# A change to a kernel

A Trainium2 kernel in raw Bass. Each change is traced through the code before it is run; then its result is given, and at the end why.

## The inputs

The reference program's inputs, by name, type and shape:

~~~text
x: float32 [8, 256, 512]
ctx_2048: float32 [8, 256, 512]
mask_BxS2_bk0: bool [8, 256]
L0_attn_q_weight: float32 [512, 512]
L0_attn_k_weight: float32 [512, 512]
L0_attn_v_weight: float32 [512, 512]
L0_attn_o_weight: float32 [512, 512]
L0_attn_q_bias: float32 [512]
L0_attn_k_bias: float32 [512]
L0_attn_v_bias: float32 [512]
L0_attn_o_bias: float32 [512]
L0_ffn_Wg: float32 [1408, 512]
L0_ffn_Wu: float32 [1408, 512]
L0_ffn_Wd: float32 [512, 1408]
L0_ffn_Wr: float32 [8, 512]
L0_ffn_Ag: float32 [8, 16, 512]
L0_ffn_Bg: float32 [8, 1408, 16]
L0_ffn_Au: float32 [8, 16, 512]
L0_ffn_Bu: float32 [8, 1408, 16]
L0_ffn_Ad: float32 [8, 16, 1408]
L0_ffn_Bd: float32 [8, 512, 16]
L1_attn_Wq: float32 [512, 512]
L1_attn_bq: float32 [512]
L1_attn_Wk: float32 [512, 512]
L1_attn_bk: float32 [512]
L1_attn_Wv: float32 [512, 512]
L1_attn_bv: float32 [512]
L1_attn_Wo: float32 [512, 512]
L1_attn_bo: float32 [512]
L1_xattn_ssm_kernel: float32 [32, 512]
L1_xattn_D: float32 [32]
L1_ffn_w1: float32 [2048, 512]
L1_ffn_b1: float32 [2048]
L1_ffn_ln_g: float32 [2048]
L1_ffn_ln_b: float32 [2048]
L1_ffn_w2: float32 [512, 2048]
L1_ffn_b2: float32 [512]
~~~

## The kernel

This version passes the check below. Parts that the changes do not touch are left out, as marked.

~~~python
from contextlib import ExitStack
import numpy as np
import concourse.bass as bass
from concourse import mybir
F32 = mybir.dt.float32
F32R = mybir.dt.float32r
BF16 = mybir.dt.bfloat16
ALU = mybir.AluOpType
ACT = mybir.ActivationFunctionType
AX = mybir.AxisListType
P = 128
B, T, D = 8, 256, 512
N = B * T
KT = D // P
CHUNK = 64
# ... lines 16 to 21 left out
HEADS0, HD0 = 32, 16
GROUPS1, HD1 = 8, 64
DFF, FT = 1408, 11
E_, R_ = 8, 16
INNER, IT = 2048, 16
SH, SD = 32, 8
TB = T // P
class Chain:
    def __init__(self, engine, sem, i=None, per=0):
        self.engine, self.sem, self.i, self.per, self.n = engine, sem, i, per, 0
    def step(self, instruction):
        instruction.then_inc(self.sem, 1)
        self.n += 1
        self.engine.wait_ge(self.sem, self.n if self.i is None else self.i * self.per + self.n)
# ... lines 36 to 48 left out
def attention0_prepare(nc, io, sem, keep):
# ... lines 50 to 56 left out
    with ExitStack() as ctx:
# ... lines 58 to 88 left out
        s_ = {n: sem(f"a0_{n}") for n in names}
# ... lines 90 to 94 left out
        with nc.Block() as block:
# ... lines 96 to 111 left out
            def _(pool):
# ... lines 113 to 118 left out
                for w in range(2):
                    src = turned_rows(beta[:, w, :, :].rearrange("a k p -> a (k p)"))
                    dst = order[:, w, :].rearrange("a (h e d j) -> a h e d j", h=2, e=2, d=HD0)
                    for h in range(2):
                        pool.tensor_copy(dst[:, h], src[:, h]).then_inc(s_["beta_turned"], 1)
# ... lines 124 to 129 left out
            def _(dve):
                ch = Chain(dve, s_["steps"])
                def weight_scales(first):
                    for w in (first, first + 1):
                        dve.wait_ge(got_w[w], 16 * ROWS_IN[w])
                        dve.tensor_reduce(big[:, w * KT:(w + 1) * KT], natural[:, w, :, :], AX.X, ALU.max,
                                          apply_absolute_value=True).then_inc(s_["steps"], 1)
                    ch.n += 2
                    dve.wait_ge(s_["steps"], ch.n)
# ... lines 139 to 152 left out
                dve.memset(keep["ks"][0][32:64, :, :].bitcast(F32), 1.0).then_inc(s_["consts"], 1)
                ch.step(dve.memset(pow2[:, :], 2.0 ** -(DECOMP - 1)))
                for k in range(KT):
                    dve.wait_ge(got_x[k], 16)
                    dve.tensor_reduce(columns(mx, k), chunked(xf, k), AX.X, ALU.max).then_inc(s_["steps"], 1)
                    dve.tensor_reduce(columns(mn, k), chunked(xf, k), AX.X, ALU.min).then_inc(s_["steps"], 1)
                    ch.n += 2
                dve.wait_ge(s_["steps"], ch.n)
# ... lines 161 to 264 left out
            def _(act):
                def lift(w):
# ... lines 267 to 269 left out
                    for o in range(KT):
                        last = act.activation(lifted[:, w % 2, o, :], natural[:, w, o, :], ACT.Identity, bias=offset[:, 0:1],
                                              scale=big[:, w * KT + o:w * KT + o + 1])
# ... lines 273 to 278 left out
                def take_lifted(w):
                    for k in range(KT):
                        n = w * KT + k
                        act.wait_ge(s_["turn_done"], n + 1)
                        act.activation(keep["wt"][:, w, k, :], turned[n % 2][:, :], ACT.Identity, bias=offset[:, 1:2]
# ... lines 284 to 287 left out
                def rounded(k):
                    act.wait_ge(s_["mul_ready"], k + 1)
                    act.activation(xf[:, k, :], xf[:, k, :], ACT.Identity, bias=offset[:, 0:1]).then_inc(s_["round_ready"], 1)
# ... lines 291 to 293 left out
                act.activation(pdiag[:, :], keep["ident"][0:NC, 0:NC], ACT.Copy, scale=peak[:, :]).then_inc(s_["pdiag_ready"], 1)
# ... lines 295 to 311 left out
def attention0_core(nc, io, sem, keep):
    HALF = HEADS0 // 2
    SLOTS = HALF // 2
    NS = 2 * B
    RING = 3
# ... lines 317 to 323 left out
    for s in STEPS:
        for j in range(SLOTS):
# ... lines 326 to 344 left out
    with ExitStack() as ctx:
# ... lines 346 to 348 left out
        hi = mk.sb("a1_hi", [P, 2, 2, F2, T], F32R)
        lo = mk.sb("a1_lo", [P, 2, 2, F2, T], F32R)
        qs = [mk.sb(f"a1_qs{n}", [P, 2 * SLOTS, T], F32R) for n in range(2)]
        ks, vv = keep["ks"], keep["vv"]
# ... lines 353 to 357 left out
        ctxt = mk.sb("a1_ctxt", [P, D])
        ring = [mk.ps(f"a1_ring{n}", [P, 512]) for n in range(RING)]
        sT = [mk.ps(f"a1_sT{n}", [P, 2, TB, T]) for n in range(2)]
        pav = mk.ps("a1_pav", [P, 2, T])
        ring_done, ring_read = sem("a1_ring_done"), sem("a1_ring_read")
        y_added, hi_done, lo_done = sem("a1_y_added"), sem("a1_hi_done"), sem("a1_lo_done")
        stack_in = [sem(f"a1_stack_in{n}") for n in range(4)]
        max_in = [sem(f"a1_max_in{n}") for n in range(4)]
        sT_done, exp_done, av_done = sem("a1_sT_done"), sem("a1_exp_done"), sem("a1_av_done")
        v_turned, back_turned, turn_read = sem("a1_v_turned"), sem("a1_back_turned"), sem("a1_turn_read")
        tok_steps = sem("a1_tok_steps")
        def y_order(s, w):
            n = 0
            for x in STEPS:
                for kind, y_s in ((0, x + 4), (1, x + 4), (2, x + 2)):
                    if real(y_s):
                        n += 1
                        if (kind, y_s) == (w, s):
                            return n
        with nc.Block() as block:
            @block.sync
            def _(sp):
                for s in STEPS:
                    m = s + 1
                    if real(m):
                        sp.wait_ge(ring_read, ring_at["max", m] + 1)
                        for e in range(2):
                            sp.dma_start(qs[m // 2 % 2][e * 64 + 48:e * 64 + 49, m % 2 * SLOTS:(m % 2 + 1) * SLOTS, :].bitcast(F32),
                                         negmax[e * SLOTS:(e + 1) * SLOTS, m % 2, :].bitcast(F32)).then_inc(max_in[m % 4], 16)
                    a = s + 4
# ... lines 388 to 402 stand in the diff
                    b, f0 = s // 2, s % 2 * F2
                    pool.wait_ge(ring_read, ring_at["qkv"[w], s] + 1)
                    yv = y[:, w, :, :].rearrange("p f (c t) -> p f c t", t=CHUNK)
                    cb = keep["cb"][:, w, f0:f0 + F2, b * CB_:(b + 1) * CB_]
                    pool.tensor_tensor(yv, yv, cb.unsqueeze(3).broadcast_to([P, F2, CB_, CHUNK]), ALU.add
                                       ).then_inc(y_added, 1)
                def low(s, w):
                    pool.wait_ge(hi_done, 2 * s + w + 1)
                    if w == 0 and s >= 2:
                        pool.wait_ge(stack_in[(s - 2) % 4], 16 * 12 * ((s - 2) // 4 + 1))
                    pool.tensor_tensor(lo[:, s % 2, w, :, :], y[:, w, :, :], hi[:, s % 2, w, :, :], ALU.subtract
                                       ).then_inc(lo_done, 1)
                for s in STEPS:
                    if real(s + 4):
                        add(s + 4, 0)
                        add(s + 4, 1)
                        low(s + 4, 0)
                        low(s + 4, 1)
                    if real(s + 2):
                        add(s + 2, 2)
            @block.scalar
            def _(act):
                def high(s, w):
                    act.wait_ge(y_added, y_order(s, w))
                    if w == 0 and s >= 2:
                        act.wait_ge(stack_in[(s - 2) % 4], 16 * 12 * ((s - 2) // 4 + 1))
                    act.activation(hi[:, s % 2, w, :, :], y[:, w, :, :], ACT.Copy).then_inc(hi_done, 1)
                def gather(s, half):
                    act.wait_ge(av_done, 4 * s + 2 * half + 2)
                    g = s % 2 * 4 + half * 2
                    act.activation(av[:, s // 2 % 2, g:g + 2, :], pav[:, :, :], ACT.Copy).then_inc(turn_read, 1)
                for s in STEPS:
                    for j in range(SLOTS):
                        if real(s):
                            n = s * SLOTS + j
# ... lines 438 to 440 left out
                            act.activation(prob[:, n % 4, :, :, :], sT[n % 2][:, :, :, :], ACT.Exp).then_inc(exp_done, 1)
                        if j == 1 and real(s - 1):
                            gather(s - 1, 1)
                        if j == 2 and real(s + 1):
                            act.wait_ge(v_turned, s + 2)
                            act.activation(vv[:, (s + 1) % 2, :, :, 0:HD0],
                                           pav[:, :, :].rearrange("p n (h d) -> p n h d", d=HD0), ACT.Copy).then_inc(turn_read, 1)
# ... lines 448 to 457 left out
            def _(dve):
                def scale(s, w):
# ... lines 460 to 462 left out
                    if s >= 1:
                        if w < 2:
                            dve.wait_ge(lo_done, 2 * (s - 1) + w + 1)
# ... lines 466 to 471 left out
                def extremes(s):
                    dve.wait_ge(turn_read, turn_at["back", s] + 1)
                    src = keep["cf"][:, :, (s - 2) * P:(s - 1) * P].rearrange("p k (c t) -> p k c t", t=CHUNK)
                    chunks = slice((s - 2) * TB, (s - 1) * TB)
                    dve.tensor_reduce(keep["mx"][:, :, chunks], src, AX.X, ALU.max)
                    dve.tensor_reduce(keep["mn"][:, :, chunks], src, AX.X, ALU.min)
                for s in STEPS:
                    for j in range(SLOTS):
                        if real(s + 2):
                            for e in range(2):
                                n = ring_at["s", s + 2, j, e]
                                dve.wait_ge(ring_done, n + 1)
                                dve.tensor_reduce(rowmax[:, s % 2, :, e * SLOTS + j],
                                                  ring[n % RING][:, :].rearrange("p (q t) -> p q t", t=T),
                                                  AX.X, ALU.max, negate=True).then_inc(ring_read, 1)
                        if j < 2 and real(s + 4):
                            scale(s + 4, j)
# ... lines 489 to 495 left out
                        if j in (3, 4) and ends(s):
# ... lines 497 to 500 left out
                            src = ring[n % RING][:, :].rearrange("p (h d) -> p h d", d=32)
                            dve.reciprocal(rinv[:, j - 3, :], src[:, :, HD0]).then_inc(tok_steps, 1)
                            dve.wait_ge(tok_steps, 2 * (s - 2) + j - 2)
                            dve.tensor_tensor(ctxt[:, (j - 3) * 256:(j - 2) * 256].rearrange("p (h d) -> p h d", d=HD0),
                                              src[:, :, 0:HD0], spread(rinv[:, j - 3, :], HD0), ALU.mult).then_inc(ring_read, 1)
                        if j == 5 and real(s + 2):
                            scale(s + 2, 2)
# ... lines 508 to 511 left out
            def _(pe):
# ... lines 513 to 525 left out
                def values(s, g):
                    pe.wait_ge(exp_done, s * SLOTS + 2 * g + 2)
# ... lines 528 to 533 left out
                    for t in range(TB):
                        for h in range(4):
                            pair = s * SLOTS + 2 * g + h // 2
# ... lines 537 to 539 left out
                for s in STEPS:
                    for j in range(SLOTS):
                        if real(s):
                            par, pair, n = s // 2 % 2, s % 2 * SLOTS + j, s * SLOTS + j
                            if j == 0:
                                pe.wait_ge(max_in[s % 4], 32 * (s // 4 + 1))
                            if n >= 2:
                                pe.wait_ge(exp_done, n - 1)
                            for t in range(TB):
                                for e in range(2):
                                    rows = slice(e * 64, e * 64 + 49)
                                    last = pe.matmul(sT[n % 2][:, e, t, :], ks[par][rows, pair, t * P:(t + 1) * P],
                                                     qs[par][rows, pair, :], start=True, stop=True)
                            last.then_inc(sT_done, 1)
                        if real(s + 2):
                            par, pair = (s + 2) // 2 % 2, s % 2 * SLOTS + j
                            if j == 0:
                                pe.wait_ge(stack_in[(s + 2) % 4], 16 * 12 * ((s + 2) // 4 + 1))
                            dst = [claim(ring_at["s", s + 2, j, e]) for e in range(2)]
                            for q in range(TB):
                                for e in range(2):
                                    rows = slice(e * 64, e * 64 + 48)
                                    last = pe.matmul(dst[e][:, q * T:(q + 1) * T], qs[par][rows, pair, q * P:(q + 1) * P],
                                                     ks[par][rows, pair, :], start=True, stop=True)
                                    if q == TB - 1:
# ... lines 565 to 567 left out
                        if j == 2 and real(s + 1):
                            m = s + 1
                            dst = claim(ring_at["max", m])
                            pe.wait_ge(ring_read, ring_at["s", m, SLOTS - 1, 1] + 1)
# ... lines 572 to 606 left out
def moments(dve, ch, r, stats, var_ready):
# ... lines 608 to 610 left out
    dve.tensor_scalar(stats[:, 8:9], stats[:, 7:8], EPS, None, ALU.add).then_inc(var_ready, 1)
def inverse_roots(pool, stats, n, var_ready, at, root_ready, keep):
    pool.wait_ge(var_ready, at)
    pool.tensor_tensor(stats[:, n, 9:10], stats[:, n, 8:9], keep["neghalf"][:, :], ALU.pow).then_inc(root_ready, 1)
CT, RAW, EARLY = 3, 5, 3
HALF_FF = DFF // 2
AD_CUT = ((0, 6), (6, FT))
PIECES = ([("a", w, 0) for w in range(2)] + [("t", 0, c) for c in range(2)] + [("g", k, c) for k in range(KT) for c in range(2)]
          + [("u", k, c) for k in range(KT) for c in range(2)])
def row_of(rows, n):
    return rows[0][:, n, :] if n < EARLY * TB else rows[1][:, n - EARLY * TB, :]
def batch_of(rows, b):
    return rows[0][:, b * TB:(b + 1) * TB, :] if b < EARLY else rows[1][:, (b - EARLY) * TB:(b - EARLY + 1) * TB, :]
def load_context(sp, io, ct, cf, b, landed):
    sp.dma_start(ct[:, b % CT, :, :], io["ctx"][b * T:(b + 1) * T, :].rearrange("(n p) f -> p n f", p=P)).then_inc(landed, 16)
    sp.dma_start(cf[:, b % CT, :, :], io["ctxFM"].rearrange("(k p) t -> p k t", p=P)[:, :, b * T:(b + 1) * T]).then_inc(landed, 16)
# ... lines 627 to 630 left out
def load_weights(sp, io, raw, n, landed):
    kind, a, c = PIECES[n]
    dst = staged_piece(raw, n)
    if kind in "gu":
        src = io["WgT" if kind == "g" else "WuT"][a * P:(a + 1) * P, c * HALF_FF:(c + 1) * HALF_FF]
    elif kind == "a":
        src, dst = io["AuT" if a else "AgT"].rearrange("(k p) e -> p k e", p=P), dst.rearrange("p (k e) -> p k e", e=E_ * R_)
    else:
        src = io["AdT"].rearrange("(f p) e -> p f e", p=P)[:, AD_CUT[c][0]:AD_CUT[c][1], :]
        dst = dst.rearrange("p (f e) -> p f e", e=E_ * R_)
    sp.dma_start(dst, src).then_inc(landed, 16)
def attention0_finish(nc, io, sem, keep):
    NT = N // P
    RING, RR = 4, 8
# ... lines 645 to 648 left out
    rows = (Maker(nc, first).sb("x_first", [P, EARLY * TB, D], side="right"),
            fix.sb("x_rows1", [P, NT - EARLY * TB, D], side="right"))
# ... lines 651 to 655 left out
    with ExitStack() as ctx:
# ... lines 657 to 684 left out
        stats = mk.sb("a2_stats", [P, NT, 6])
# ... lines 686 to 689 left out
        names = ("got_w", "consts", "diag_made", "rows_done", "rows_read", "sel_made", "steps", "col_ready", "peaks_turned", "pdiag_ready", "peaks_spread",
                 "bias_ready", "inv_ready", "cb_ready", "cbpart_ready", "sub_ready", "mul_ready", "round_ready", "quant_ready", "acc_done",
                 "y_ready", "summed", "mean_ready", "square_ready", "eps_added", "root_steps", "root_ready", "ahead")
        s_ = {n: sem(f"a2_{n}") for n in names}
# ... lines 694 to 696 left out
        def chunks(b):
            return slice(b * CB_, (b + 1) * CB_)
# ... lines 699 to 701 left out
        with nc.Block() as block:
            @block.sync
            def _(sp):
# ... lines 705 to 709 left out
                sp.dma_start(mask8[:, :, :], io["mask"].unsqueeze(0).broadcast_to([P, B, T])).then_inc(s_["ahead"], 16)
# ... lines 711 to 716 left out
            def _(pool):
# ... lines 718 to 723 left out
                for n in range(NT):
# ... lines 725 to 731 left out
                    pool.tensor_tensor(stats[:, n, 5:6], stats[:, n, 1:2], stats[:, n, 4:5], ALU.mult
                                       ).then_inc(s_["root_ready"], 1)
            @block.vector
            def _(dve):
# ... lines 736 to 742 left out
                dve.tensor_tensor(cmp[:, :], mx, cbias[:, :], ALU.subtract).then_inc(s_["bias_ready"], 1)
# ... lines 744 to 763 left out
                def scale(b):
# ... lines 765 to 788 left out
                dve.tensor_tensor(cbpart[:, 1, :], cbrow[:, :], cbpart[:, 0, :], ALU.subtract).then_inc(s_["cbpart_ready"], 1)
# ... lines 790 to 818 left out
            def _(act):
                def diagonal(w, scalar):
                    for o in range(KT):
                        last = act.activation(diag[:, w, o, :], keep["ident"][:, :], ACT.Copy, scale=scalar[:, o:o + 1])
                    last.then_inc(s_["diag_made"], 1)
                def rounded(b):
                    act.wait_ge(s_["mul_ready"], b + 1)
                    act.activation(flat[:, :, chunks(b), :], flat[:, :, chunks(b), :], ACT.Identity, bias=plus[:, :]
# ... lines 827 to 841 left out
                for i in range(B + 2):
                    if i + 2 < B:
                        rounded(i + 2)
                    for q in range(TB):
                        n = (i - 1) * TB + q
                        if 0 <= n < NT:
# ... lines 848 to 850 left out
                            act.activation(junk[:, q, :], row_of(rows, n), ACT.Square, bias=stats[:, n, 1:2],
                                           accum_out=stats[:, n, 2:3]).then_inc(s_["square_ready"], 1)
                    for q in range(TB):
                        n = (i - 2) * TB + q
                        if 0 <= n < NT:
                            act.wait_ge(s_["root_ready"], n + 1)
                            act.activation(row_of(rows, n), row_of(rows, n), ACT.Identity, bias=stats[:, n, 5:6],
                                           scale=stats[:, n, 4:5])
# ... lines 859 to 893 left out
def attention0(nc, io, sem, keep):
    with ExitStack() as ctx:
# ... lines 896 to 902 left out
        with ExitStack() as early:
            mk = Maker(nc, early)
            own.update(ks=[mk.sb(f"a1_ks{n}", [P, HEADS0 // 2, T], F32R) for n in range(2)],
# ... lines 906 to 927 left out
def load_entry(sp, io, entry, e, landed):
    f, n = e % FT, (e - 1) % FT
    sp.dma_start(entry[:, e % 2, 0:P], io["Bg"][:, f * P:(f + 1) * P]).then_inc(landed, 16)
    sp.dma_start(entry[:, e % 2, P:2 * P], io["Bu"][:, f * P:(f + 1) * P]).then_inc(landed, 16)
    sp.dma_start(entry[:, e % 2, 2 * P:], io["WdT"][n * P:(n + 1) * P, :]).then_inc(landed, 16)
def cross_attention(nc, io, sem, keep):
    NT = N // P
    HALF = HALF_FF
    rows, ct, cf, mask8, raw = (keep["rows1"][n] for n in ("rows", "ct", "cf", "mask8", "raw"))
# ... lines 937 to 953 left out
    with keep["rows1"]["held"], ExitStack() as ctx:
        mk = Maker(nc, ctx)
        mask = mk.sb("c_mask", [P, 2, T])
        shut = mk.sb("c_shut", [P, 2, T])
# ... lines 958 to 960 left out
        score = mk.sb("c_score", [P, 2, T])
# ... lines 962 to 966 left out
        stats = mk.sb("c_stats", [P, NT, 10])
        lags = mk.sb("c_lags", [SH, P + D])
        skip = mk.sb("c_skip", [SH, 1])
        pxf = [mk.ps(f"c_pxf{i}", [P, 512]) for i in range(2)]
        psc = [mk.ps(f"c_psc{i}", [P, 512]) for i in range(2)]
# ... lines 972 to 978 stand in the diff
        stored = sem("c_stored")
        piece_in = [sem(f"c_piece_in{u}") for u in range(RAW)]
        def parts(n):
            kind, a, c = PIECES[n]
# ... lines 983 to 987 left out
        with nc.Block() as block:
            @block.sync
            def _(sp):
                def load_x(b):
                    sp.wait_ge(s_["added"], TB * (b - CT + 1))
# ... lines 993 to 1014 left out
            def _(pool):
                pool.wait_ge(s_["got_taps"], 32)
                pool.tensor_tensor(lags[:, P:P + 1], lags[:, P:P + 1], skip[:, :], ALU.add).then_inc(s_["skip_added"], 1)
                for s in range(NT + 5):
# ... lines 1019 to 1024 stand in the diff
                    n = s
                    if n < NT:
                        if n >= 2:
                            pe.wait_ge(s_["xf_ready"], n - 1)
                        for k in range(KT):
                            last = pe.transpose(pxf[n % 2][:, k * P:(k + 1) * P], row_of(rows, n)[:, k * P:(k + 1) * P],
                                                keep["ident"][:, :])
                        last.then_inc(s_["xf_done"], 1)
                    n = s - 1
                    if 0 <= n < NT:
                        pe.wait_ge(s_["xf_ready"], n + 1)
# ... lines 1036 to 1042 stand in the diff
                        last.then_inc(s_["sc_done"], 1)
                    n = s - 3
                    if 0 <= n < NT:
                        pe.wait_ge(s_["pt_ready"], n + 1)
                        if n >= 2:
                            pe.wait_ge(s_["added"], n - 1)
# ... lines 1049 to 1051 left out
                        last.then_inc(s_["out_done"], 1)
                    n = s - 2
                    if 0 <= n < NT:
                        pe.wait_ge(s_["exp_done"], n + 1)
                        if n >= 2:
                            pe.wait_ge(s_["pt_ready"], n - 1)
# ... lines 1058 to 1060 left out
                        last.then_inc(s_["pt_done"], 1)
            @block.scalar
            def _(act):
                for s in range(NT + 6):
# ... lines 1065 to 1072 left out
                    if 0 <= n < NT:
                        act.wait_ge(s_["max_ready"], n + 1)
                        if n >= 2:
                            act.wait_ge(s_["pt_done"], n - 1)
                        act.activation(prob[:, n % 2, :], score[:, n % 2, :], ACT.Exp, bias=negmax[:, n:n + 1],
                                       accum_out=rowsum[:, n:n + 1]).then_inc(s_["exp_done"], 1)
                    n = s - 2
                    if 0 <= n < NT:
                        act.wait_ge(s_["pt_done"], n + 1)
                        if n >= 2:
                            act.wait_ge(s_["out_done"], n - 1)
                        act.activation(probT[:, n % 2, :, :], ppt[n % 2][:, 0:T].rearrange("p (t q) -> p t q", q=P),
                                       ACT.Copy).then_inc(s_["pt_ready"], 1)
                    if s < NT:
                        for n in pieces_of(s):
# ... lines 1088 to 1093 stand in the diff
                        act.dma_start(io["x2"][n * P:(n + 1) * P, :], row_of(rows, n)).then_inc(stored, 16)
                act.wait_ge(stored, 16 * (NT - EARLY * TB))
            @block.vector
            def _(dve):
                ms = Chain(dve, s_["mask_steps"])
                sc = Chain(dve, s_["score_steps"])
                ch = Chain(dve, s_["steps"])
                def make_mask(b):
                    ms.step(dve.tensor_copy(mask[:, b % 2, :], mask8[:, b, :]))
                    dve.tensor_scalar(shut[:, b % 2, :], mask[:, b % 2, :], BLOCKED, -BLOCKED, ALU.mult, ALU.add
                                      ).then_inc(s_["mask_made"], 1)
                    dve.tensor_reduce(valid[:, b:b + 1], mask[:, b % 2, :], AX.X, ALU.max).then_inc(s_["mask_made"], 1)
                make_mask(0)
                for s in range(NT + 5):
                    n = s - 1
                    if 0 <= n < NT:
                        b = n // TB
                        dve.wait_ge(s_["sc_done"], n + 1)
# ... lines 1112 to 1120 stand in the diff
                    if 0 <= n < NT:
                        b, y = n // TB, row_of(rows, n)
                        dve.wait_ge(s_["exp_done"], n + 1)
                        ch.step(dve.reciprocal(factor[:, n:n + 1], rowsum[:, n:n + 1]))
                        ch.step(dve.tensor_tensor(factor[:, n:n + 1], factor[:, n:n + 1], valid[:, b:b + 1], ALU.mult))
                        dve.wait_ge(s_["out_done"], n + 1)
                        dve.scalar_tensor_tensor(y, pout[n % 2][:, :], factor[:, n:n + 1], y, ALU.mult, ALU.add
                                                 ).then_inc(s_["added"], 1)
                        dve.wait_ge(s_["added"], n + 1)
                        moments(dve, ch, y, stats[:, n, :], s_["var_ready"])
# ... lines 1131 to 1142 stand in the diff
                            dve.tensor_tensor(parts(n)[1], staged_piece(raw, n), parts(n)[0], ALU.subtract).then_inc(s_["w_low"], 1)
STAGES.append(cross_attention)
FRONT = 13 * KT * D * 4
def attention1_front(mk, start):
# ... lines 1147 to 1152 left out
def expert_feedforward(nc, io, sem, keep):
    ER = E_ * R_
    SCALING = 2.0
    NS = B * FT
# ... lines 1157 to 1159 left out
    INDEX = {tj: n for n, tj in enumerate(ORDER)}
    PREPARE = ("x0", "x1", "lg", "z0", "z1", "mk0", "mk1", "low")
    MISC = {}
    for step in range(-1, B + 1):
# ... lines 1164 to 1173 left out
    with own["rows"], own["held"], ExitStack() as ctx:
# ... lines 1175 to 1195 left out
        stats = mk.sb("f_stats", [P, TB, 10])
# ... lines 1197 to 1203 left out
        names = ("rank_made", "x_turned", "raw_ready", "hi_ready", "lo_ready", "misc_read", "lg_done",
                 "lg_ready", "exp_ready", "route_steps", "grown_ready", "masks_turned", "masks_ready", "a_done", "low_ready",
                 "lowh_ready", "lowl_ready", "gate_ready", "hid_ready", "hh_ready", "hl_ready", "taken", "down_done",
                 "pout_read", "one_read", "two_read", "tw_steps", "tw_ready", "z_done", "bg_high", "bg_ready", "wd_high", "wd_ready", "entry_split", "tail_steps", "var_ready", "root_ready",
                 "x_ready", "got_next", "got_nw", "got_more", "nw_high", "nw_low", "nx_turned", "nx_high", "nx_low")
        s_ = {n: sem(f"f_{n}") for n in names}
# ... lines 1210 to 1215 left out
        with nc.Block() as block:
            @block.sync
            def _(sp):
                def load_attention(n, dst, landed):
                    sp.dma_start(dst[:, :, :], io["W1" + "qkvo"[n]].rearrange("(k p) o -> p k o", p=P)).then_inc(landed, 16)
# ... lines 1221 to 1233 left out
            def _(pool):
                def x_low(b):
                    pool.wait_ge(s_["hi_ready"], b + 1)
                    pool.tensor_tensor(xlo[b % 2][:, :, :], raw_x, xhi[b % 2][:, :, :], ALU.subtract).then_inc(s_["lo_ready"], 1)
                def low_low(b):
                    pool.wait_ge(s_["lowh_ready"], b + 1)
                    pool.tensor_tensor(lowl[:, b % 2, :, :, :], raw_low, lowh[:, b % 2, :, :, :], ALU.subtract
                                       ).then_inc(s_["lowl_ready"], 1)
                def roots(b):
                    for q in range(TB):
                        inverse_roots(pool, stats, q, s_["var_ready"], b * TB + q + 1, s_["root_ready"], keep)
# ... lines 1245 to 1253 left out
                for n in range(2):
                    for h in range(2):
                        pool.wait_ge(s_["nw_high"], 2 * n + h + 1)
                        part = slice(h * KT // 2, (h + 1) * KT // 2)
                        pool.tensor_tensor(nw[1][:, n, part, :], nstaging[n][:, part, :], nw[0][:, n, part, :],
                                           ALU.subtract).then_inc(s_["nw_low"], 1)
# ... lines 1260 to 1396 left out
            def _(act):
# ... lines 1398 to 1400 left out
                def store_x(b):
                    act.wait_ge(s_["x_ready"], (b + 1) * TB)
# ... lines 1403 to 1451 left out
                def next_high(n, h):
                    act.wait_ge(gu_done[0], NS)
                    act.wait_ge(s_["got_nw"], 32)
                    part = slice(h * KT // 2, (h + 1) * KT // 2)
                    act.activation(nw[0][:, n, part, :], nstaging[n][:, part, :], ACT.Copy).then_inc(s_["nw_high"], 1)
# ... lines 1457 to 1463 left out
                for t in range(NS + 3):
# ... lines 1465 to 1477 left out
                    if t < NS + 2:
                        lo, hi, item = group(t)
# ... lines 1480 to 1482 left out
                        act.activation(hh[:, t % 2, lo:hi, :], hid[:, lo:hi, :], ACT.Copy).then_inc(s_["hh_ready"], 1)
# ... lines 1484 to 1498 left out
                for q in range(TB):
                    act.wait_ge(s_["nx_turned"], q + 1)
                    src = gu[(NS - 3 + q) % 3][:, :, :].rearrange("p w t -> p (w t)").rearrange("p (k t) -> p k t", k=KT)
                    act.activation(nxh[:, :, q * P:(q + 1) * P], src, ACT.Copy).then_inc(s_["nx_high"], 1)
# ... lines 1503 to 1508 left out
            def _(dve):
# ... lines 1510 to 1519 left out
                def route_start(b):
# ... lines 1521 to 1524 left out
                    dve.tensor_tensor(routed(0), routed(0), by_token(peak[:, :]), ALU.subtract).then_inc(s_["lg_ready"], 1)
# ... lines 1526 to 1530 left out
                def route_choose(k):
                    src = 1 + k
# ... lines 1533 to 1565 left out
                def hidden_low(t):
                    lo, hi, _ = group(t)
# ... lines 1568 to 1578 left out
                def expand_low(e):
                    dve.wait_ge(s_["bg_high"], e + 1)
                    dve.tensor_tensor(bg[:, e % BR, 1, :, :], entry[:, e % 2, 0:2 * P].rearrange("p (w c) -> p w c", w=2),
                                      bg[:, e % BR, 0, :, :], ALU.subtract).then_inc(s_["bg_ready"], 1)
# ... lines 1583 to 1608 left out
                def normal(b):
                    for q in range(TB):
                        x = xt[:, b % XT, q, :]
                        dve.wait_ge(s_["root_ready"], b * TB + q + 1)
                        dve.tensor_scalar(x, x, stats[:, q, 6:7], stats[:, q, 9:10], ALU.subtract, ALU.mult
                                          ).then_inc(s_["x_ready"], 1)
                    dve.wait_ge(s_["x_ready"], (b + 1) * TB)
# ... lines 1616 to 1666 left out
                for q in range(TB):
                    dve.wait_ge(s_["nx_high"], q + 1)
                    src = gu[(NS - 3 + q) % 3][:, :, :].rearrange("p w t -> p (w t)").rearrange("p (k t) -> p k t", k=KT)
# ... lines 1670 to 1684 left out
        self.rows = mk.at(rows_at, "x_rows", [P, N // P, D])
# ... lines 1686 to 1700 left out
def attention1(nc, io, sem, keep):
    G = GROUPS1
    PR = G // 2
    RING = 3
# ... lines 1705 to 1723 left out
    for step in STEPS:
# ... lines 1725 to 1727 left out
    with ExitStack() as ctx:
# ... lines 1729 to 1745 left out
        stats = mk.sb("d_stats", [P, B, TB, 8])
# ... lines 1747 to 1758 left out
        s_ = {n: sem(f"d_{n}") for n in names}
# ... lines 1760 to 1764 left out
        with nc.Block() as block:
            @block.sync
            def _(sp):
# ... lines 1768 to 1786 left out
                def store_x(b, q):
                    sp.wait_ge(s_["x_ready"], b * TB + q + 1)
# ... lines 1789 to 1827 left out
            def _(pool):
# ... lines 1829 to 1835 left out
                for step in STEPS:
# ... lines 1837 to 1849 left out
                    for q in range(TB):
                        if real(step + 1):
                            weigh(step + 1, q)
                        if real(b):
                            n = b * TB + q
                            pool.wait_ge(s_["var_ready"], n + 1)
# ... lines 1856 to 1858 left out
                            pool.tensor_tensor(stats[:, b, q, 1:2], stats[:, b, q, 0:1], keep["neghalf"][:, :], ALU.pow
                                               ).then_inc(s_["root_ready"], 1)
# ... lines 1861 to 1864 left out
            def _(pe):
# ... lines 1866 to 1897 left out
                def scores(b, pr):
# ... lines 1899 to 1901 left out
                    if pr >= SETS:
                        pe.wait_ge(s_["exp_done"], 2 * TB * (n - SETS + 1))
# ... lines 1904 to 1916 left out
                def turn_probabilities(b, pr):
                    n = b * PR + pr
                    if pr < SETS:
                        pe.wait_ge(s_["exp_done"], 2 * TB * (b * PR + PR - SETS + pr + 1))
# ... lines 1921 to 1983 left out
            def _(act):
                def split(n):
                    act.activation(w[0][:, n, :, :], staging[n % 2][:, :, :], ACT.Copy).then_inc(s_["w_high"], 1)
                def high_part(b, wi, half):
                    n = ring_at["qk"[wi] + str(half), b]
                    act.wait_ge(s_["ring_done"], n + 1)
                    for f in range(2):
                        o = half * 2 + f
                        act.activation(high[:, b % 2, wi, o, :], ring[n % RING][:, f * T:(f + 1) * T], ACT.Identity,
                                       bias=beta[:, wi, o:o + 1]).then_inc(s_["high_done"], 1)
                def exponentials(b, pr):
                    n = b * PR + pr
                    act.wait_ge(s_["shift_done"], n + 1)
                    for e in range(2):
                        for q in range(TB):
                            act.activation(prob[:, pr, e, q, :], square[pr % SETS][e][:, q, :], ACT.Exp, scale=SCALE,
                                           bias=shift[:, pr, e, q:q + 1], accum_out=total[:, pr, e, q:q + 1]
                                           ).then_inc(s_["exp_done"], 1)
# ... lines 2002 to 2018 left out
                def scale_piece(c):
                    act.wait_ge(s_["winv_ready"], 2)
                    act.wait_ge(got_w[c % 2], 16 * (PIECES // 2 + c // 2 + 1))
                    act.activation(wraw[c % 2], wraw[c % 2], ACT.Identity, scale=winv[:, c // KT:c // KT + 1],
                                   bias=offset[:, 0:1]).then_inc(s_["w_scaled"], 1)
# ... lines 2024 to 2068 left out
            def _(dve):
# ... lines 2070 to 2085 left out
                def feature_low(b, j):
                    n = b * PR + j
                    dve.wait_ge(s_["fh_done"], n + 1)
                    dve.tensor_tensor(fl[:, j, :], pav[:, :], fh[:, j, :], ALU.subtract).then_inc(s_["fl_done"], 1)
# ... lines 2090 to 2097 left out
                def inverse_total(b, pr):
                    n = b * PR + pr
                    dve.wait_ge(s_["exp_done"], 2 * TB * (n + 1))
# ... lines 2101 to 2105 left out
                def residual(b, q):
# ... lines 2107 to 2112 left out
                    dve.bn_aggr(stats[:, b, q, 6:8], stats[:, b, q, 0:6]).then_inc(s_["var_ready"], 1)
                def normal(b, q):
                    x = xt[:, b, q, :]
                    dve.wait_ge(s_["root_ready"], b * TB + q + 1)
                    dve.tensor_scalar(x, x, stats[:, b, q, 6:7], stats[:, b, q, 1:2], ALU.subtract, ALU.mult
                                      ).then_inc(s_["x_ready"], 1)
# ... lines 2119 to 2133 left out
                for step in STEPS:
# ... lines 2135 to 2171 left out
                    if far and step + 2:
                        for q in range(TB):
                            n = ring_at[f"x{q}", step + 2]
                            dve.wait_ge(s_["xh_done"], (step + 1) * TB + q + 1)
                            dve.tensor_tensor(xl[:, :, q * P:(q + 1) * P], ring[n % RING][:, :].rearrange("p (k t) -> p k t", k=KT),
                                              xh[:, :, q * P:(q + 1) * P], ALU.subtract).then_inc(s_["ring_read"], 1)
# ... lines 2178 to 2233 left out
def long_convolution(nc, io, sem, keep):
    NT = N // P
# ... lines 2236 to 2238 left out
    HALF = SD // 2
    COLS = HALF * SD + HALF
    YS = B * COLS
    RING = 4
    QR, ZR = 3, 2
    loads = keep.pop("loads")
    ctr, toep, rows = loads.ctr, loads.toep, loads.rows
# ... lines 2246 to 2250 left out
    with ExitStack() as ctx:
# ... lines 2252 to 2260 left out
        stats = mk.sb("e_stats", [P, NT, 6])
        brow = mk.sb("g_brow", [4, INNER])
        bhigh = mk.sb("g_bhigh", [4, INNER], F32R)
        py = [g["p1"][:, n * 512:(n + 1) * 512] for n in range(RING)]
# ... lines 2265 to 2271 left out
        s_ = {n: sem(f"e_{n}") for n in names}
# ... lines 2273 to 2288 left out
        with nc.Block() as block:
# ... lines 2290 to 2322 left out
            def _(pool):
# ... lines 2324 to 2333 left out
                def root(n):
# ... lines 2335 to 2341 left out
                    pool.tensor_tensor(stats[:, n, 5:6], stats[:, n, 1:2], stats[:, n, 4:5], ALU.mult
                                       ).then_inc(s_["root_ready"], 1)
# ... lines 2344 to 2358 left out
            def _(act):
                def queries(n):
# ... lines 2361 to 2363 left out
                    src = px[:, :].rearrange("p (s i) -> p s i", i=SD)
# ... lines 2365 to 2367 left out
                def widen(n):
# ... lines 2369 to 2372 left out
                    src = ctr[:, n // 2 % 2, :, :, n % 2 * 2 * SD:(n % 2 + 1) * 2 * SD].rearrange(
# ... lines 2374 to 2400 left out
                for n in range(NT):
# ... lines 2402 to 2404 left out
                    if n == 12:
                        act.wait_ge(s_["t_turned"], 2)
                        act.wait_ge(s_["t_consts"], 4)
                        act.activation(g["q1f"][:, 0, :, :], px[:, :].rearrange("p (k t) -> p k t", k=KT), ACT.Identity,
                                       bias=g["minus"][:, :]).then_inc(s_["t_read"], 1)
# ... lines 2410 to 2522 left out
                    dve.tensor_tensor_reduce(x, pz[:, :], x, 1.0, 0.0, ALU.add, ALU.add, stats[:, n, 0:1]).then_inc(s_["added"], 1)
# ... lines 2524 to 2560 left out
def ternary_feedforward(nc, io, sem, keep):
    NT = N // P
# ... lines 2563 to 2584 left out
    with own["held"], ExitStack() as ctx:
# ... lines 2586 to 2593 left out
        stats = mk.sb("g_stats", [P, NT, 10])
# ... lines 2595 to 2601 left out
        s_ = {n: sem(f"g_{n}") for n in names}
# ... lines 2603 to 2605 left out
        with nc.Block() as block:
# ... lines 2607 to 2645 left out
            def _(act):
# ... lines 2647 to 2656 left out
                def quantised(t):
# ... lines 2658 to 2660 left out
                    act.activation(q1f[:, t % 2, :, :], pq1[:, :].rearrange("p (k t) -> p k t", k=KT), ACT.Identity,
                                   bias=minus[:, :]).then_inc(s_["turn_read"], 1)
# ... lines 2663 to 2814 left out
                        dve.scalar_tensor_tensor(x, pout[:, :], row2[:, t, 6:7], x, ALU.mult, ALU.add).then_inc(s_["added"], 1)
# ... lines 2816 to 2869 left out
            def sem(name):
                used.append(nc.alloc_semaphore(name=name))
                return used[-1]
# ... lines 2873 to 2889 left out
~~~

## The check

Each version is built for the chip and then run in the instruction-level simulator with its race detector on. The run must end, and the outputs must be finite and agree with the reference within bounds. A version can fail by a data race, a semaphore race, a deadlock, NaN or inf, wrong values, a read of memory that it has not written, or a refusal by the build. The simulator fills memory that was never written with NaN and refuses most reads of bytes that still belong to an earlier tile. The race detector takes semaphore waits and drains, with what follows from them, as order. Queue order serves between TensorE's matmuls and transposes, except in the row-tile case below; on another engine it does not order a compute instruction's write after an earlier compute instruction's read, whatever the distance. It also counts as data races, when nothing orders them, two engines on one PSUM bank and 32-partition quadrant, reads included; two matmuls from different row tiles of one tiling mode into one bank and quadrant; and two Pool instructions in which different Q7 cores both read or both write the same 16 partitions, the cores being counted from each operand's start partition. A wait on an engine's compute instruction covers its earlier compute instructions. Most reads of SBUF or PSUM bytes last written under another tensor's name are refused, padding included.

## Change 1, to the kernel above

~~~diff
--- before.py
+++ after.py
@@ -388,15 +388,15 @@
                     if real(a):
                         if real(s):
                             sp.wait_ge(sT_done, SLOTS * s + SLOTS)
-                        sp.wait_ge(hi_done, 2 * a + 2)
-                        sp.wait_ge(lo_done, 2 * a + 2)
                         pairs = slice(a % 2 * SLOTS, (a % 2 + 1) * SLOTS)
-                        for r, (kp, qp) in enumerate(((0, 0), (0, 1), (1, 0))):
-                            for e in range(2):
-                                rows = slice(e * 64 + r * HD0, e * 64 + (r + 1) * HD0)
-                                for stack, part, w in ((qs, qp, 0), (ks, kp, 1)):
+                        for w, stack, part, done, places in ((0, qs, hi, hi_done, (0, 2)), (1, ks, hi, hi_done, (0, 1)),
+                                                             (0, qs, lo, lo_done, (1,)), (1, ks, lo, lo_done, (2,))):
+                            sp.wait_ge(done, 2 * a + w + 1)
+                            for r in places:
+                                for e in range(2):
+                                    rows = slice(e * 64 + r * HD0, e * 64 + (r + 1) * HD0)
                                     sp.dma_start(stack[a // 2 % 2][rows, pairs, :].bitcast(F32),
-                                                 (hi, lo)[part][:, a % 2, w, e, :].bitcast(F32)).then_inc(stack_in[a % 4], 16)
+                                                 part[:, a % 2, w, e, :].bitcast(F32)).then_inc(stack_in[a % 4], 16)
             @block.gpsimd
             def _(pool):
                 def add(s, w):
@@ -972,7 +972,7 @@
         ppt = [mk.ps(f"c_ppt{i}", [P, 512]) for i in range(2)]
         pout = [mk.ps(f"c_pout{i}", [P, 512]) for i in range(2)]
         names = ("got_entry", "got_small", "mask_made", "mask_steps", "xf_done", "xf_ready", "sc_done", "score_steps", "max_ready",
-                 "exp_done", "pt_done", "pt_ready", "out_done", "added", "steps", "var_ready", "root_ready", "x_ready",
+                 "exp_done", "pt_done", "pt_ready", "out_done", "added", "steps", "var_ready", "root_ready", "shift_ready", "x_ready",
                  "w_high", "w_low", "got_taps", "skip_added", "taps_out")
         s_ = {n: sem(f"c_{n}") for n in names}
         got_x = [sem(f"c_got_x{u}") for u in range(CT)]
@@ -1019,6 +1019,9 @@
                     n = s - 4
                     if 0 <= n < NT:
                         inverse_roots(pool, stats, n, s_["var_ready"], n + 1, s_["root_ready"], keep)
+                        pool.wait_ge(s_["root_ready"], n + 1)
+                        pool.tensor_scalar(stats[:, n, 8:9], stats[:, n, 6:7], stats[:, n, 9:10], -1.0, ALU.mult, ALU.mult
+                                           ).then_inc(s_["shift_ready"], 1)
             @block.tensor
             def _(pe):
                 for s in range(NT + 3):
@@ -1036,7 +1039,7 @@
                         if n // TB >= CT:
                             pe.wait_ge(got_x[n // TB % CT], 32 * (n // TB // CT))
                         if n >= 2:
-                            pe.wait_ge(s_["score_steps"], 2 * n - 2)
+                            pe.wait_ge(s_["score_steps"], n - 1)
                         for k in range(KT):
                             last = pe.matmul(psc[n % 2][:, 0:T], xf[:, n % 2, k, :], cf[:, n // TB % CT, k, :],
                                              start=(k == 0), stop=(k == KT - 1))
@@ -1088,6 +1091,11 @@
                             if n >= RAW:
                                 act.wait_ge(piece_in[n % RAW], 16 * (n // RAW))
                             act.activation(parts(n)[0], staged_piece(raw, n), ACT.Copy).then_inc(s_["w_high"], 1)
+                    n = s - 4
+                    if 0 <= n < NT:
+                        act.wait_ge(s_["shift_ready"], n + 1)
+                        act.activation(row_of(rows, n), row_of(rows, n), ACT.Identity, bias=stats[:, n, 8:9],
+                                       scale=stats[:, n, 9:10]).then_inc(s_["x_ready"], 1)
                     n = s - 5
                     if EARLY * TB <= n < NT:
                         act.wait_ge(s_["x_ready"], n + 1)
@@ -1112,9 +1120,8 @@
                         if n >= 2:
                             dve.wait_ge(s_["exp_done"], n - 1)
                         dve.wait_ge(s_["mask_made"], 2 * b + 2)
-                        sc.step(dve.scalar_tensor_tensor(score[:, n % 2, :], psc[n % 2][:, 0:T], D ** -0.5, mask[:, b % 2, :],
-                                                         ALU.mult, ALU.mult))
-                        sc.step(dve.tensor_tensor(score[:, n % 2, :], score[:, n % 2, :], shut[:, b % 2, :], ALU.add))
+                        sc.step(dve.scalar_tensor_tensor(score[:, n % 2, :], psc[n % 2][:, 0:T], D ** -0.5, shut[:, b % 2, :],
+                                                         ALU.mult, ALU.add))
                         dve.tensor_reduce(negmax[:, n:n + 1], score[:, n % 2, :], AX.X, ALU.max, negate=True
                                           ).then_inc(s_["max_ready"], 1)
                     n = s - 3
@@ -1131,12 +1138,6 @@
                     n = s - 1
                     if 0 <= n < NT and n % TB == 0 and n // TB + 1 < B:
                         make_mask(n // TB + 1)
-                    n = s - 4
-                    if 0 <= n < NT:
-                        y = row_of(rows, n)
-                        dve.wait_ge(s_["root_ready"], n + 1)
-                        dve.tensor_scalar(y, y, stats[:, n, 6:7], stats[:, n, 9:10], ALU.subtract, ALU.mult
-                                          ).then_inc(s_["x_ready"], 1)
                     if s < NT:
                         for n in pieces_of(s):
                             dve.wait_ge(s_["w_high"], n + 1)
~~~

### Trace

**Step 1, the hunks in order.**
- `attention0_core`, sync queue: the twelve stack copies per `a` are reordered into four groups. Each has its own wait on `hi_done` or `lo_done`. Touched: `hi`, `lo`, `qs`, `ks`, `stack_in`.
- `cross_attention`, `names`: adds `shift_ready`.
- Pool: after `inverse_roots`, waits on `root_ready` and writes `stats[:, n, 8:9]`.
- PE: the `score_steps` wait goes from `2 * n - 2` to `n - 1`, before `psc[n % 2]` is rewritten.
- ACT: new in-place Identity on `row_of(rows, n)`, `n = s - 4`, incrementing `x_ready`.
- DVE: two score steps become one, reading `shut` in place of `mask`.
- DVE: the `n = s - 4` normalisation and its `root_ready` wait are removed.

**Step 2, are the same twelve copies made?** The old triples are (kp, qp) = (0,0), (0,1), (1,0). So `qs` takes hi at r = 0 and 2, lo at r = 1. `ks` takes hi at r = 0 and 1, lo at r = 2. The new tuples are `(0, qs, hi, ..., (0, 2))`, `(1, ks, hi, ..., (0, 1))`, `(0, qs, lo, ..., (1,))`, `(1, ks, lo, ..., (2,))`. They match. The count is 4 + 4 + 2 + 2 = 12, so each `a` still adds 192 and the waits `16 * 12 * (...)` keep their meaning. Sources and destinations keep their slices.

**Step 3, is each source ready?** For a = 0 the waits are `hi_done` 1, 2, then `lo_done` 1, 2. For a = 5 they are 11, 12, 11, 12. `high(s, w)` and `low(s, w)` count `2 * s + w + 1`, the order `low` itself assumes in `pool.wait_ge(hi_done, 2 * s + w + 1)`. Each wait names the instruction that wrote the part being copied. Calls to `high` are in left-out lines, but that printed wait fixes their count.

**Step 4, can `hi` be overwritten while Pool's `low` reads it?** A hi copy no longer waits on `lo_done`. `high(a + 2, 0)` waits for all 192 of `stack_in[a % 4]`, which includes the last copies, issued after `lo_done >= 2a + 2`. So both subtractions are finished. `high(a + 2, 1)` follows that wait on ACT. `low(a + 2, 0)` has the same full wait before rewriting `lo`.

**Step 5, does `stack_in` now mix rounds?** Copies for a = 4 increment `stack_in[0]`, whose round-one waiters are PE, `high(2, 0)` and `low(2, 0)`. At s = 0 the sync queue first waits `sT_done >= SLOTS`, which follows PE's wait on round one. `high(4, 0)` follows `high(2, 0)` on ACT and needs `y_added` from `add(4, 0)`, issued after `low(2, 0)` on Pool. The first copy waits on `high(4, 0)`, so all three waiters have passed. That same `sT_done` wait protects the overwritten `qs` and `ks` pairs. The four waits together equal the old conjunction, so no new cycle arises in this queue.

**Step 6, the Pool shift.** `moments` ends with `stats[:, 8:9]` = `stats[:, 7:8]` + EPS and `var_ready`. Pool reads column 8 for pow, writes column 9, then overwrites column 8. Is that write ordered after pow's read? `pool.wait_ge(s_["root_ready"], n + 1)` waits for pow's completion, and it also orders the read of column 9. DVE's write of column 8 precedes through `var_ready`. Column 6 comes from moments' earlier instructions, which a wait on the later DVE instruction covers; the removed code also used it as mean. Operands are SBUF [P, 1] fp32 from partition 0, so each core serves its own partitions. No PSUM is involved. The value is mean · rstd · −1, so x · rstd + shift equals (x − mean) · rstd. Column 8's old value has no later reader in the printed lines.

**Step 7, the PE threshold.** `sc.step` now runs once per tile, so the count after tile t is t + 1. PE tile 2 rewrites `psc[0]`, last read by tile 0: n − 1 = 1. Tile 7 needs tile 5, count 6, and waits 6. Tile 15 needs tile 13, count 14, and waits 14. The old value would have been too high; the new one is exact, and the step's increment is on the instruction that reads PSUM. Chain counts itself, so `ch` and `ms` are unaffected.

**Step 8, score arithmetic.** `shut` is `mask * BLOCKED - BLOCKED`: 0 when open, −BLOCKED when shut. Open positions are unchanged. Shut ones become scaled score − BLOCKED rather than exactly −BLOCKED. With another position open they vanish after exp if BLOCKED is large; its value is left out. If all are shut, does anything become inf or NaN? The row maximum is subtracted, so the sum is at least 1 and its reciprocal finite, and `valid` = 0 clears the factor. Finite and zero, as before.

**Step 9, mask and score hazards.** `make_mask(b + 1)` rewrites the slot of b − 1 during tile 2b. `shut` was last read by tile 2b − 1's step, which its Chain waited for. `mask` is now read only by the two `mask_made` instructions, covered by `dve.wait_ge(s_["mask_made"], 2 * b + 2)` for b − 1. The reduction after the score step waits through `sc`. `score[n % 2]` is rewritten after `exp_done >= n - 1`, and that exp waited on `max_ready`, so the earlier reduction has read it too. The new instruction has one PSUM and one SBUF tensor input, legal for VectorE.

**Step 10, the row written by ACT.** Earlier accesses to row n are PE's transpose, DVE's residual and DVE's moments. ACT waits `shift_ready >= n + 1`, which follows `var_ready`, after the moments' reads. The residual waited for `out_done`, after the PE transpose. Scale and bias columns 9 and 8 are covered by the same wait: column 9 is an earlier Pool instruction. The store waits `x_ready >= n + 1` explicitly, so the DMA does not depend on ACT queue order. Its increments now all come from ACT, one per tile.

**Step 11, may ACT's new wait deadlock?** Take ACT step 8, tile 4. It needs DVE's tile 4 in step 7, which needs `sc_done` for tile 6 and `out_done` for tile 4. PE makes both in its step 7. The second needs ACT's `pt_ready` for tile 4, from ACT step 6, already passed. PE's transpose of tile 7 needs `xf_ready` 6, tile 5, and the score needs tile 6; that producer's placement is left out. DVE step 7 needs `exp_done` for tiles 4 and 4, which precede ACT's step-6 transpose evacuation. `w_high` waits up to DVE step 6 use ACT steps up to 6. Step 4 is the first trip, for tile 0, with the same distances. The last, tile 15, is ACT step 19 of 22; Pool step 19 and DVE step 18 both exist in their ranges. No printed edge points back to ACT's current step.

**Step 12, the removed DVE block.** Its `root_ready` wait goes with it. DVE's remaining work touches other tiles' stats and pieces of `raw`, so no printed access relied on it. Pool's new wait still consumes that semaphore.

**Step 13, weighing.** No fault follows from the printed lines. The riskiest new access is ACT's in-place write of row n, closed by `act.wait_ge(s_["shift_ready"], n + 1)`. Remaining doubt lies in the unprinted BLOCKED, the placement of `xf_ready` and unseen waiters. The forecast is a pass.

Verdict before the run: it passes the check (chance of passing: 88 in 100).

### Result

The version passed the check. It also gave the right result on a Trainium2 chip.

## Why change 1 passed

A near version was refused by the build:

~~~text
AssertionError: Cannot rearrange SBTensorHandle or PSumTensorHandle across different partitions
  line 929, in attention0: attention0_core(nc, io, sem, own)
  line 379, in attention0_core: @block.sync
  line 404, in _: first_stacks()
  line 389, in first_stacks: src = part[:, 0, w, e, :].rearrange("(d j) t -> d j t", j=SLOTS)
~~~

From that version to this one (the hunks that bear on the fault; 4 others are left out):

~~~diff
--- before.py
+++ after.py
@@ -379,15 +378,4 @@
             @block.sync
             def _(sp):
-                def first_stacks():
-                    for g, landed in enumerate((stack_first, stack_in[0])):
-                        for w, stack, part, done, places in ((0, qs, hi, hi_done, (0, 2)), (1, ks, hi, hi_done, (0, 1)),
-                                                             (0, qs, lo, lo_done, (1,)), (1, ks, lo, lo_done, (2,))):
-                            sp.wait_ge(done, w + 1)
-                            for r in places:
-                                for e in range(2):
-                                    rows = slice(e * 64 + r * HD0, e * 64 + (r + 1) * HD0)
-                                    src = part[:, 0, w, e, :].rearrange("(d j) t -> d j t", j=SLOTS)
-                                    sp.dma_start(stack[0][rows, g * SLOTS // 2:(g + 1) * SLOTS // 2, :].bitcast(F32),
-                                                 src[:, g * SLOTS // 2:(g + 1) * SLOTS // 2, :].bitcast(F32)).then_inc(landed, 16)
                 for s in STEPS:
                     m = s + 1
@@ -401,16 +389,13 @@
                         if real(s):
                             sp.wait_ge(sT_done, SLOTS * s + SLOTS)
-                        if a == 0:
-                            first_stacks()
-                            continue
-                        sp.wait_ge(hi_done, 2 * a + 2)
-                        sp.wait_ge(lo_done, 2 * a + 2)
                         pairs = slice(a % 2 * SLOTS, (a % 2 + 1) * SLOTS)
-                        for r, (kp, qp) in enumerate(((0, 0), (0, 1), (1, 0))):
-                            for e in range(2):
-                                rows = slice(e * 64 + r * HD0, e * 64 + (r + 1) * HD0)
-                                for stack, part, w in ((qs, qp, 0), (ks, kp, 1)):
+                        for w, stack, part, done, places in ((0, qs, hi, hi_done, (0, 2)), (1, ks, hi, hi_done, (0, 1)),
+                                                             (0, qs, lo, lo_done, (1,)), (1, ks, lo, lo_done, (2,))):
+                            sp.wait_ge(done, 2 * a + w + 1)
+                            for r in places:
+                                for e in range(2):
+                                    rows = slice(e * 64 + r * HD0, e * 64 + (r + 1) * HD0)
                                     sp.dma_start(stack[a // 2 % 2][rows, pairs, :].bitcast(F32),
-                                                 (hi, lo)[part][:, a % 2, w, e, :].bitcast(F32)).then_inc(stack_in[a % 4], 16)
+                                                 part[:, a % 2, w, e, :].bitcast(F32)).then_inc(stack_in[a % 4], 16)
             @block.gpsimd
             def _(pool):
~~~

The copy is delicate because its two sides differ in shape. The source `part[:, a % 2, w, e, :].bitcast(F32)` has 128 partitions; the destination `stack[a // 2 % 2][rows, pairs, :]` has 16 partitions and 8 pairs, with 16 × 8 = 128. This version leaves the source's partition dimension whole and lets the copy pair the elements.

The near version wanted half the pairs at a time, so it split the source with `.rearrange("(d j) t -> d j t", j=SLOTS)`. The message names that line: "Cannot rearrange SBTensorHandle or PSumTensorHandle across different partitions". The deciding rule comes from the message. The SBUF and DMA pages fit it: partitions come from dim 0 alone.

Splitting the waits stays sound. Each group waits `sp.wait_ge(done, 2 * a + w + 1)`, naming the writer of its part, and 4 + 4 + 2 + 2 = 12 copies keep the total at 192. Reuse of `hi` and `lo` is held by `16 * 12 * ((s - 2) // 4 + 1)`.

In `cross_attention`, `act.wait_ge(s_["shift_ready"], n + 1)` orders ACT's in-place write after the moments and both scalars. `pe.wait_ge(s_["score_steps"], n - 1)` matches one step per tile. What the run would do with either loosened is not run.

The trace in hindsight. The forecast was right. Step 2 decided the part that the near version broke: twelve copies, with "Sources and destinations keep their slices". It did not set the 128 source partitions against the 16 by 8 destination. Steps 6 to 12 covered the other hunks. Recounted: `a` = 5 waits 11, 12, 11, 12; tile 15 waits 14 for tile 13; ACT's last tile is at step 19 of 22.

Step 3 rested on unprinted calls to `high`, step 8 on the unprinted BLOCKED, step 11 on the unprinted placement of `xf_ready`. The pass settles these for the checker, and the chip's right result agrees for the run made.

To carry over. When SBUF copies are regrouped, check that each source view keeps its partition dimension whole, that each group waits for its own part's writer, and that the semaphore total its waiters expect is unchanged.
